# A change to a kernel

A Trainium2 kernel in Tile for eight cores. Each change is traced through the code before it is run; then its result is given, and at the end why.

## The inputs

From the reference program:

~~~python
kernel_name = 'mk_flamingo_gated_d1_seqx_r8_f7473f'
~~~

The reference program's inputs, by name, type and shape, before any split over the cores:

~~~text
x: bfloat16 [8, 256, 128]
ctx_512: bfloat16 [8, 64, 64]
g_xattn: bfloat16 [1]
g_ffn: bfloat16 [1]
L0_xattn_Wk: bfloat16 [128, 128]
L0_xattn_bk: bfloat16 [128]
L0_xattn_Wq: bfloat16 [128, 128]
L0_xattn_bq: bfloat16 [128]
L0_xattn_Wv: bfloat16 [128, 128]
L0_xattn_bv: bfloat16 [128]
L0_xattn_Wck: bfloat16 [64, 128]
L0_xattn_bck: bfloat16 [128]
L0_xattn_Wcq: bfloat16 [128, 128]
L0_xattn_bcq: bfloat16 [128]
L0_xattn_Wcv: bfloat16 [64, 128]
L0_xattn_bcv: bfloat16 [128]
L0_xattn_Wp: bfloat16 [128, 128]
L0_xattn_bp: bfloat16 [128]
L0_ffn_Wr: bfloat16 [128, 8]
L0_ffn_br: bfloat16 [8]
L0_ffn_ln_g: bfloat16 [128]
L0_ffn_ln_b: bfloat16 [128]
L0_ffn_W1: bfloat16 [8, 128, 512]
L0_ffn_b1: bfloat16 [8, 512]
L0_ffn_W2: bfloat16 [8, 512, 128]
L0_ffn_b2: bfloat16 [8, 128]
~~~

## The kernel

This version passes the check below.

~~~python
import numpy as np
from concourse import bass, mybir
F32, F16, B16 = mybir.dt.float32, mybir.dt.float16, mybir.dt.bfloat16
AF, OP = mybir.ActivationFunctionType, mybir.AluOpType
EPS = 1e-5
EPS2 = EPS * EPS / (1.0 + EPS)
CLN = float((1.0 + EPS) ** -0.5)
SHIFT = 4.0
SCALE = float(1.0 / np.sqrt(8.0))
ET = mybir.EngineType
BRANCH = [ET.PE, ET.Activation, ET.DVE, ET.Pool, ET.SP]
ALL_OK = 128
DVE_EXPERTS = (1, 3, 5, 7)
def input_shard_spec():
    s = ("core_a", "core_b", "hbm")
    return {"x": (s, None, None), "ctx_512": (s, None, None)}
def kernel(tc, ins, outs):
    from contextlib import ExitStack
    nc = tc.nc
    V, S, G, T = nc.vector, nc.scalar, nc.gpsimd, nc.tensor
    out = outs[0]
    var = (np.arange(128) // 8) % 4
    cf = np.zeros((128, 32), np.float32)
    for j in range(4):
        cf[:, j] = var == j
    cf[:, 4] = (var == 0) | (var == 1)
    cf[:, 5] = (var == 2) | (var == 3)
    for r in range(4):
        for p in range(2):
            cf[:, 17 + 2 * r + p] = (np.arange(128) // 32 == r) & (var % 2 == p)
        cf[:, 25 + r] = np.arange(128) // 32 == r
    cf[:, 8:16] = np.arange(8)[None]
    cf[:, 16] = -SHIFT
    c16 = np.eye(128, dtype=np.float16)
    thr = np.empty((128, 2, 32), np.float32)
    for t in range(2):
        thr[:, t, 0:16] = (2.0**-15 * (np.arange(128) + 128 * t + 1))[:, None]
        thr[:, t, 16:32] = 2.0**-15 * 64
    thr_d = nc.inline_tensor(thr, name="thr")
    cf_d = nc.inline_tensor(cf, name="cf")
    id32_d = nc.inline_tensor(np.eye(128, dtype=np.float32), name="id32")
    c16_d = nc.inline_tensor(c16, name="c16")
    W = {k: ins["L0_xattn_" + k] for k in ("Wk", "Wq", "Wv", "Wck", "Wcq", "Wcv", "Wp")}
    bia = {k: ins["L0_xattn_" + k] for k in ("bk", "bq", "bv", "bck", "bcq", "bcv", "bp")}
    Fn = {k: ins["L0_ffn_" + k] for k in ("Wr", "br", "ln_g", "ln_b", "W1", "b1", "W2", "b2")}
    with ExitStack() as es:
        cp = es.enter_context(tc.sbuf_pool(name="const", bufs=1))
        wk = es.enter_context(tc.sbuf_pool(name="work", bufs=2))
        pp = es.enter_context(tc.sbuf_pool(name="probs", bufs=16))
        hp = es.enter_context(tc.sbuf_pool(name="hid", bufs=6))
        sl = es.enter_context(tc.sbuf_pool(name="slow", bufs=1))
        ps = es.enter_context(tc.psum_pool(name="ps", bufs=4))
        pa = es.enter_context(tc.psum_pool(name="pa", bufs=1))
        pe = es.enter_context(tc.psum_pool(name="pe", bufs=2))
        def load(eng, shape, dtype, src, name):
            t = cp.tile(shape, dtype, name=name)
            eng.dma_start(out=t[:], in_=src)
            return t
        SY = nc.sync
        rows = cp.tile([6, 128], B16, name="rows")
        rb = cp.tile([1, 384], B16, name="rb")
        def row(eng, i, n):
            eng.dma_start(out=rows[i : i + 1, :], in_=n[:].unsqueeze(0))
        ms = tc.manual_schedule()
        ms.__enter__()
        x_sb = load(SY, [128, 2, 128], B16, ins["x"][0].rearrange("(t p) c -> p t c", p=128), "x_sb")
        k16 = load(S, [128, 128], F16, c16_d[:, :], "k16")
        row(G, 0, bia["bq"])
        wkk = load(SY, [128, 128], B16, W["Wk"][:, :], "wk")
        cst = load(S, [128, 32], F32, cf_d[:, :], "cst")
        row(G, 1, bia["bk"])
        wq = load(SY, [128, 128], B16, W["Wq"][:, :], "wq")
        row(G, 2, bia["bcq"])
        half = cp.tile([128, 2], F32, name="half")
        V.memset(half[:, 0:1], -0.5)
        V.memset(half[:, 1:2], 0.5)
        zf = cp.tile([128, 512], F16, name="zf")
        V.memset(zf[:], 0.0)
        warm = cp.tile([1, 2], F32, name="warm")
        S.activation(warm[:, 0:1], zf[0:1, 0:1], AF.Exp)
        ctx = load(S, [64, 64], B16, ins["ctx_512"][0], "ctx")
        wcq = load(SY, [128, 128], B16, W["Wcq"][:, :], "wcq")
        wck = load(S, [64, 128], B16, W["Wck"][:, :], "wck")
        row(G, 3, bia["bck"])
        wv = load(SY, [128, 128], B16, W["Wv"][:, :], "wv")
        wcv = load(S, [64, 128], B16, W["Wcv"][:, :], "wcv")
        gg = cp.tile([128, 2], B16, name="gg")
        id16 = k16[:]
        onec = cp.tile([128, 1], F16, name="onec")
        V.memset(onec[:], 1.0)
        ones = cp.tile([1, 128], F16, name="ones")
        V.memset(ones[:], 1.0)
        va = cp.tile([128, 2, 16, 9], F16, name="va")
        V.memset(va[:], 1.0)
        vcx = cp.tile([128, 4, 2, 2, 9], F16, name="vcx")
        V.memset(vcx[:], 0.0)
        V.memset(vcx[0:64, :, :, 0, 8:9], 1.0)
        V.memset(vcx[64:128, :, :, 1, 8:9], 1.0)
        zrow = cp.tile([1, 32, 9], B16, name="zrow")
        V.memset(zrow[:], 0.0)
        V.memset(zrow[:, :, 8:9], 1e-30)
        zrow = zrow[:].rearrange("p h d -> p (h d)")
        def warmup(dst, n):
            for _ in range(n):
                T.matmul(dst, zf[:, 0:128], zf[:], start=True, stop=True, skip_group_check=True)
        f_ps = ps.tile([128, 512], F32, name="f_ps", tag="s")
        warmup(f_ps[:], 8)
        st = cp.tile([128, 2, 6], F32, name="st")
        mv = [cp.tile([128, 2], F32, name=f"mv{t}") for t in range(2)]
        rs = [cp.tile([128, 2], F32, name=f"rs{t}") for t in range(2)]
        xn = [cp.tile([128, 128], F16, name=f"xn{t}") for t in range(2)]
        xnT = cp.tile([128, 256], F16, name="xnT")
        for t in range(2):
            V.bn_stats(st[:, t, :], x_sb[:, t, :])
            V.bn_aggr(mv[t][:], st[:, t, :])
            V.tensor_scalar(rs[t][:, 1:2], mv[t][:, 1:2], EPS, None, OP.add)
            G.tensor_tensor(rs[t][:, 0:1], rs[t][:, 1:2], half[:, 0:1], OP.pow)
        rT_ps = pe.tile([128, 6], F32, name="rT_ps", tag="y")
        T.matmul(rT_ps[:, 0:4], rows[0:4, :], id16[0:4, 0:4], start=True, stop=True)
        rowsT = cp.tile([128, 6], F32, name="rowsT")
        S.copy(rowsT[:, 0:4], rT_ps[:, 0:4])
        qmb = cp.tile([128, 2, 4, 128], F16, name="qmb")
        qm = [qmb[:, t] for t in range(2)]
        kT = cp.tile([128, 128], F16, name="kT")
        km = [cp.tile([128, 4, 128], F16, name=f"km{t}") for t in range(2)]
        qcm = cp.tile([128, 2, 256], F16, name="qcm")
        kcm = cp.tile([128, 8, 64], F16, name="kcm")
        for t in range(2):
            V.tensor_scalar(xn[t][:], x_sb[:, t, :], mv[t][:, 0:1], rs[t][:, 0:1], OP.subtract, OP.mult)
        def xpose(t):
            xT_ps = ps.tile([128, 128], F32, name=f"xT_ps{t}", tag="s")
            T.matmul(xT_ps[:], xn[t][:], id16, start=True, stop=True)
            S.copy(xnT[:, t * 128 : t * 128 + 128], xT_ps[:])
        def proj_qk(t):
            c = slice(t * 128, t * 128 + 128)
            if t == 0:
                q_ps = ps.tile([128, 128], F32, name="q_ps", tag="s")[:]
                k_ps = ps.tile([128, 128], F32, name="k_ps", tag="s")[:]
            else:
                q_ps, k_ps = A[1][:, 0:128], A[1][:, 128:256]
            T.matmul(q_ps, wq[:], xnT[:, c], start=True, stop=True, skip_group_check=True)
            T.matmul(k_ps, wkk[:], xnT[:, c], start=True, stop=True, skip_group_check=True)
            if t == 0:
                S.activation(kT[:], k_ps, AF.Identity, bias=rowsT[:, 1:2])
            return q_ps, k_ps
        def kmask(t, k_ps):
            V.scalar_tensor_tensor(
                km[t][:], k_ps.unsqueeze(1).to_broadcast([128, 4, 128]), rowsT[:, 1:2],
                cst[:, 25:29].unsqueeze(2).to_broadcast([128, 4, 128]), OP.add, OP.mult,
            )
        def qmask(t, q_ps):
            V.scalar_tensor_tensor(
                qm[t], q_ps.unsqueeze(1).to_broadcast([128, 4, 128]), rowsT[:, 0:1],
                cst[:, 0:4].unsqueeze(2).to_broadcast([128, 4, 128]), OP.add, OP.mult,
            )
        A = [pa.tile([128, 512], F32, name=f"A{t}") for t in range(2)]
        Y = [a[:, 0:288].rearrange("p (h d) -> p h d", d=9) for a in A]
        X2 = [a[:, 256:384] for a in A]
        xpose(0)
        q0_ps, k0_ps = proj_qk(0)
        qmask(0, q0_ps)
        kmask(0, k0_ps)
        xpose(1)
        cT_ps = pe.tile([64, 64], F32, name="cT_ps", tag="y")
        T.matmul(cT_ps[:], ctx[:], id16[0:64, 0:64], start=True, stop=True)
        ctxT = cp.tile([64, 2, 64], B16, name="ctxT")
        S.copy(ctxT[:], cT_ps[:].unsqueeze(1).to_broadcast([64, 2, 64]))
        G.dma_start(out=rb[:, 0:128], in_=bia["bv"][:].unsqueeze(0))
        G.dma_start(out=gg[:, 0:1], in_=ins["g_xattn"][:].unsqueeze(0).to_broadcast([128, 1]))
        G.dma_start(out=rb[:, 128:256], in_=bia["bcv"][:].unsqueeze(0))
        G.dma_start(out=gg[:, 1:2], in_=ins["g_ffn"][:].unsqueeze(0).to_broadcast([128, 1]))
        G.dma_start(out=rb[:, 256:384], in_=bia["bp"][:].unsqueeze(0))
        pbm = cp.tile([128, 4, 8, 8], F16, name="pbm")
        G.memset(pbm[:], 0.0)
        row2 = cp.tile([2, 128], B16, name="row2")
        SY.dma_start(out=row2[0:1, :], in_=Fn["ln_g"][:].unsqueeze(0))
        SY.dma_start(out=row2[1:2, :], in_=Fn["ln_b"][:].unsqueeze(0))
        b2r = load(G, [8, 128], B16, Fn["b2"][:, :], "b2r")
        wp = load(SY, [128, 128], B16, W["Wp"][:, :], "wp")
        wr = load(SY, [128, 8], B16, Fn["Wr"][:, :], "wr")
        brb = load(SY, [128, 8], B16, Fn["br"][:].unsqueeze(0).to_broadcast([128, 8]), "brb")
        id32 = load(SY, [128, 128], F32, id32_d[:, :], "id32")
        thr_sb = load(SY, [128, 2, 32], F32, thr_d[:, :, :], "thr_sb")
        b1r = load(SY, [8, 512], B16, Fn["b1"][:, :], "b1r")
        w1 = cp.tile([128, 8, 512], B16, name="w1")
        w2 = cp.tile([128, 8, 4, 128], B16, name="w2")
        for a in range(0, 8, 4):
            SY.dma_start(out=w1[:, a : a + 4, :], in_=Fn["W1"][a : a + 4].rearrange("e d f -> d e f"))
            SY.dma_start(
                out=w2[:, a : a + 4, :, :], in_=Fn["W2"][a : a + 4].rearrange("e (p c) d -> p e c d", c=4)
            )
        def proj_kc():
            kc_ps = pe.tile([128, 64], F32, name="kc_ps", tag="y")
            T.matmul(kc_ps[:], wck[:], ctxT[:, 0, :], start=True, stop=True)
            V.scalar_tensor_tensor(
                kcm[:], kc_ps[:].unsqueeze(1).to_broadcast([128, 8, 64]), rowsT[:, 3:4],
                cst[:, 17:25].unsqueeze(2).to_broadcast([128, 8, 64]), OP.add, OP.mult,
            )
        def proj_qc():
            qc_ps = A[0][:, 0:256]
            T.matmul(qc_ps, wcq[:], xnT[:], start=True, stop=True)
            return qc_ps
        def qcmask(t, qc_ps):
            c = slice(t * 128, t * 128 + 128)
            V.scalar_tensor_tensor(
                qcm[:, :, c], qc_ps[:, c].unsqueeze(1).to_broadcast([128, 2, 128]), rowsT[:, 2:3],
                cst[:, 4:6].unsqueeze(2).to_broadcast([128, 2, 128]), OP.add, OP.mult,
            )
        def proj_v(kb):
            v_ps = pe.tile([128, 128], F32, name="v_ps", tag="y")
            T.matmul(v_ps[:], ones[:], rb[:, 0:128], start=True, stop=False)
            T.matmul(v_ps[:], xnT[:, kb * 128 : kb * 128 + 128], wv[:], start=False, stop=True)
            V.tensor_copy(va[:, kb, :, 0:8], v_ps[:].rearrange("p (h d) -> p h d", d=8))
        def proj_vc():
            vc_ps = pe.tile([128, 128], F32, name="vc_ps", tag="y")
            T.matmul(vc_ps[:], ones[:], rb[:, 128:256], start=True, stop=False)
            T.matmul(vc_ps[:], ctxT[:].rearrange("c a k -> c (a k)"), wcv[:], start=False, stop=True)
            vcv = vc_ps[:].rearrange("p (ra s d) -> p ra s d", s=2, d=8)
            for s in range(2):
                pr = slice(64 * s, 64 * s + 64)
                V.tensor_copy(vcx[pr, :, :, s, 0:8].rearrange("p r a d -> p (r a) d"), vcv[pr, :, s, :])
        def soft(s_ps):
            p = pp.tile([128, 512], F16, name="p", tag="p")
            S.activation(p[:], s_ps[:], AF.Exp, bias=cst[:, 16:17], scale=SCALE)
            return p
        def sp_first():
            banks = [ps.tile([128, 512], F32, name="s_ps", tag="s") for _ in LO]
            for s_ps in banks:
                warmup(s_ps[:], 1)
            for r, s_ps in zip(LO, banks):
                g = slice(32 * r, 32 * r + 32)
                T.matmul(s_ps[:], kT[g, :], qm[0][g, :, :].rearrange("p j q -> p (j q)"), start=True, stop=True)
            res = [soft(s_ps) for s_ps in banks]
            for p in res:
                diag(p)
            return res
        def sp(t, kb, rr, dummy=0):
            res = []
            for r in rr:
                s_ps = ps.tile([128, 512], F32, name="s_ps", tag="s")
                warmup(s_ps[:], dummy)
                T.matmul(s_ps[:], km[kb][:, r, :], qm[t].rearrange("p j q -> p (j q)"), start=True, stop=True)
                res.append(soft(s_ps))
            return res
        def cpr(t):
            res = []
            for rr in ((0, 1), (2, 3)):
                s_ps = ps.tile([128, 512], F32, name="s_ps", tag="s")
                for i, r in enumerate(rr):
                    T.matmul(
                        s_ps[:, 256 * i : 256 * i + 256],
                        kcm[:, 2 * r : 2 * r + 2, :].rearrange("p a k -> p (a k)"),
                        qcm[:, :, t * 128 : t * 128 + 128],
                        start=True, stop=True,
                    )
                p = pp.tile([128, 512], F16, name="p", tag="p")
                S.activation(p[:], s_ps[:], AF.Exp, bias=cst[:, 16:17], scale=SCALE)
                res.append(p)
            return res
        def yzero(t):
            T.matmul(A[t][:, 0:288], ones[:], zrow, start=True, stop=False, skip_group_check=True)
        def pv_self(t, kb, r, p):
            for j in range(4):
                T.matmul(
                    Y[t][:, 4 * r + j, :], p[:, j * 128 : j * 128 + 128], va[:, kb, 4 * r + j, :],
                    start=False, stop=False, skip_group_check=True,
                )
        def pv_cross(t, P):
            for r in range(4):
                for a in range(2):
                    i = 16 + 4 * r + 2 * a
                    o = 256 * (r % 2) + 128 * a
                    T.matmul(
                        Y[t][:, i : i + 2, :], P[r // 2][:, o : o + 128], vcx[:, r, a, :, :],
                        start=False, stop=False, skip_group_check=True,
                    )
        def ynorm_a(t):
            rz = wk.tile([128, 32], F32, name="rz")
            V.reciprocal(rz[:], Y[t][:, :, 8])
            return rz
        ok = cp.tile([128, 2, 32], F16, name="ok")
        def flag(t, rz):
            w = wk.tile([128, 32], F32, name="w")
            V.tensor_tensor(w[:], rz[:], thr_sb[:, t, :], OP.mult)
            V.scalar_tensor_tensor(ok[:, t, :], rz[:], 1.0 / 6e4, w[:], OP.is_ge, OP.is_gt)
        def ynorm_b(t, rz):
            yn = wk.tile([128, 2, 128], F16, name="yn")
            V.tensor_tensor(
                yn[:].rearrange("p s (h d) -> p (s h) d", d=8), Y[t][:, :, 0:8],
                rz[:].unsqueeze(2).to_broadcast([128, 32, 8]), OP.mult,
            )
            return yn
        kept = {}
        def keep(t, name, shape, dtype):
            if (t, name) not in kept:
                kept[t, name] = cp.tile(shape, dtype, name=f"{name}_{t}")
            return kept[t, name]
        def ytrans(t, yn):
            T.matmul(A[t][:, 0:128], yn[:, 0, :], id16, start=True, stop=False, skip_group_check=True)
            T.matmul(A[t][:, 0:128], yn[:, 1, :], id16, start=False, stop=False, skip_group_check=True)
            for lhsT, rhs in ((id16, x_sb[:, t, :]), (ones[:], bpt[:])):
                T.matmul(X2[t], lhsT, rhs, start=False, stop=False, skip_group_check=True)
            yT = keep(t, "yT", [128, 128], F16)
            if t == 0:
                V.tensor_scalar(yT[:], A[t][:, 0:128], th[:, 0:1], None, OP.mult)
            else:
                S.activation(yT[:], A[t][:, 0:128], AF.Copy, scale=th[:, 0:1])
            return yT
        def yproj(t, yT):
            T.matmul(X2[t], yT[:], wp[:], start=False, stop=False, skip_group_check=True)
        def norm_a(t):
            s6 = keep(t, "s6", [128, 6], F32)
            m2 = keep(t, "m2", [128, 2], F32)
            V.bn_stats(s6[:], X2[t])
            V.bn_aggr(m2[:], s6[:])
            ve = keep(t, "ve", [128, 2], F32)
            V.tensor_scalar(ve[:, 0:1], m2[:, 1:2], EPS2, None, OP.add)
            V.tensor_scalar(ve[:, 1:2], m2[:, 1:2], EPS, None, OP.add)
            r2 = keep(t, "r2", [128, 1], F32)
            r1 = keep(t, "r1", [128, 2], F32)
            G.tensor_tensor(r2[:], ve[:, 0:1], half[:, 0:1], OP.pow)
            G.tensor_tensor(r1[:, 0:1], ve[:, 1:2], half[:, 0:1], OP.pow)
            G.tensor_tensor(r1[:, 1:2], ve[:, 0:1], half[:, 1:2], OP.pow)
            rho = keep(t, "rho", [128, 1], F32)
            G.tensor_tensor(rho[:], r1[:, 0:1], r1[:, 1:2], OP.mult)
            return m2, r2, rho
        def zcalc(t, m2, r2):
            z = keep(t, "z", [128, 128], F32)
            V.tensor_scalar(z[:], X2[t], m2[:, 0:1], r2[:], OP.subtract, OP.mult)
            return z
        def zpose(t, z, z_ps=None):
            z_ps = ps.tile([128, 136], F32, name="z_ps", tag="s") if z_ps is None else z_ps
            T.transpose(z_ps[:, 0:128], z[:], id32[:])
            hT = keep(t, "hT", [128, 128], F16)
            zT = keep(t, "zT", [128, 128], F32)
            if t == 0:
                V.tensor_scalar(hT[:], z_ps[:, 0:128], lng[:], lnT[:, 1:2], OP.mult, OP.add)
            else:
                S.activation(hT[:], z_ps[:, 0:128], AF.Identity, bias=lnT[:, 1:2], scale=lng[:])
            S.copy(zT[:], z_ps[:, 0:128])
            return hT, z_ps, zT
        def zlog(z_ps, zT):
            lg_ps = z_ps[:, 128:136]
            T.matmul(lg_ps, zT[:], wr32[:], start=True, stop=True, skip_group_check=True)
            return lg_ps
        def route(t, lg_ps, rho):
            lg = keep(t, "lg", [128, 8], F32)
            V.scalar_tensor_tensor(lg[:], lg_ps, rho[:], brb[:], OP.mult, OP.add)
            mx = keep(t, "mx", [128, 8], F32)
            V.max(mx[:], lg[:])
            return lg, mx
        def route_i(t, lg, mx):
            ix = keep(t, "ix", [128, 8], mybir.dt.uint32)
            nm = keep(t, "nm", [128, 2], F32)
            V.tensor_scalar(nm[:, 0:1], mx[:, 0:1], -1.0, None, OP.mult)
            V.max_index(ix[:], mx[:], lg[:])
            ex = keep(t, "ex", [128, 8], F32)
            sm = keep(t, "sm", [128, 1], F32)
            S.activation(ex[:], lg[:], AF.Exp, bias=nm[:, 0:1], accum_out=sm[:])
            return ix, nm, sm
        def route_g(t, ix, nm, sm, fill=lambda: None):
            V.tensor_copy(nm[:, 1:2], ix[:, 0:1])
            gt = keep(t, "gt", [128, 2], F32)
            V.reciprocal(gt[:, 0:1], sm[:])
            fill()
            V.tensor_scalar(gt[:, 1:2], gt[:, 0:1], th[:, 1:2], None, OP.mult)
            return nm, gt
        def route_m(t, nm, gt):
            gm = keep(t, "gm", [128, 8], F16)
            V.tensor_scalar(gm[:], cst[:, 8:16], nm[:, 1:2], gt[:, 1:2], OP.is_equal, OP.mult)
            return gm
        def bias2(t, gm):
            gT_ps = A[t][0:8, 128:256]
            T.matmul(gT_ps, gm[:], id16, start=False, stop=False, skip_group_check=True)
            gmT = wk.tile([8, 128], F16, name="gmT")
            S.copy(gmT[:], gT_ps)
            return gmT
        def bias2b(t, gmT):
            T.matmul(X2[t], gmT[:], b2c[:], start=False, stop=False, skip_group_check=True)
        U, H = {}, {}
        def up(t, e, hT):
            if (t, e) not in U:
                U[t, e] = ps.tile([128, 4, 128], F32, name="u", tag="s")
            u = U[t, e]
            for c in range(4):
                T.matmul(u[:, c, :], w1[:, e, c:512:4], hT[:], start=True, stop=True)
        def relu(t, e, cs=range(4)):
            u = U[t, e]
            if (t, e) not in H:
                H[t, e] = hp.tile([128, 4, 128], F16, name="h", tag="h")
            h = H[t, e]
            if e in DVE_EXPERTS:
                V.tensor_tensor(h[:], u[:], nb16[:, :, e].unsqueeze(2).to_broadcast([128, 4, 128]), OP.max)
            else:
                for c in cs:
                    S.activation(h[:, c, :], u[:, c, :], AF.Relu, bias=b1T[:, c, e : e + 1])
        def down(t, e, ye):
            h = H[t, e]
            for c in range(4):
                T.matmul(
                    ye[:, e % 4, :], h[:, c, :], w2[:, e, c, :], start=c == 0, stop=c == 3, skip_group_check=True
                )
        def gate_a(t, hf, ye, gm, eng=V):
            ym = wk.tile([128, 4, 128], F16, name="ym")
            eng.tensor_tensor(
                ym[:], ye[:], gm[:, 4 * hf : 4 * hf + 4].unsqueeze(2).to_broadcast([128, 4, 128]), OP.mult
            )
            y2 = wk.tile([128, 2, 128], F16, name="y2")
            G.tensor_tensor(y2[:], ym[:, 0:2, :], ym[:, 2:4, :], OP.add)
            y1 = wk.tile([128, 128], F16, name="y1")
            G.tensor_tensor(y1[:], y2[:, 0, :], y2[:, 1, :], OP.add)
            return y1
        def gate_b(t, y1):
            T.matmul(X2[t], id16, y1[:], start=False, stop=False, skip_group_check=True)
        def gate_c(ye, gm, e):
            ym = wk.tile([128, 2, 128], F16, name="ymh")
            V.tensor_tensor(
                ym[:], ye[:, e % 4 : e % 4 + 2, :], gm[:, e : e + 2].unsqueeze(2).to_broadcast([128, 2, 128]), OP.mult
            )
            return ym
        def gate_d(t, ym):
            for e in range(2):
                T.matmul(X2[t], id16, ym[:, e, :], start=False, stop=False, skip_group_check=True)
        def newye():
            return pe.tile([128, 4, 128], F32, name="ye", tag="y")
        def fin(t):
            ot = cp.tile([128, 128], B16, name=f"ot{t}")
            S.copy(ot[:], X2[t])
            return ot
        def diag(p):
            pv = p[:].rearrange("p (h q) -> p h q", h=4)
            G.affine_select(pv, pv, [[0, 4], [1, 128]], OP.is_ge, 0.0, base=0, channel_multiplier=-1)
        def slow():
            sa, sb, sc = (U[0, e][:].rearrange("p c q -> p (c q)") for e in (1, 2, 3))
            yf = sl.tile([128, 2, 2, 128], F16, name="yf")
            mask = sl.tile([128, 2, 256], F32, name="mask")
            V.memset(mask[:], 0.0)
            for t in range(2):
                G.affine_select(
                    mask[:, t, :], mask[:, t, :], [[-1, 256]], OP.is_ge, -1e30, base=128 * t, channel_multiplier=1
                )
            with tc.For_i(0, 2) as t:
                qs = sl.tile([128, 4, 128], F16, name="qs")
                V.tensor_copy(qs[:].unsqueeze(1), qmb[:, bass.ds(t, 1), :, :])
                qcs = sl.tile([128, 2, 128], F16, name="qcs")
                V.tensor_copy(qcs[:], qcm[:, :, bass.ds(t * 128, 128)])
                with tc.For_i(0, 4) as r:
                    sm = sl.tile([128, 4, 256], F32, name="sm")
                    for jj, bank in enumerate((sa, sb)):
                        for j in range(2):
                            for kb in range(2):
                                o = 256 * j + 128 * kb
                                T.matmul(
                                    bank[:, o : o + 128], qs[:, 2 * jj + j, :],
                                    km[kb][:, bass.ds(r, 1), :].rearrange("p o k -> p (o k)"),
                                    start=True, stop=True, skip_group_check=True,
                                )
                        V.tensor_tensor(
                            sm[:, 2 * jj : 2 * jj + 2, :], bank.rearrange("p (j k) -> p j k", j=2),
                            mask[:, bass.ds(t, 1), :].to_broadcast([128, 2, 256]), OP.add,
                        )
                    for a in range(2):
                        T.matmul(
                            sa[:, 128 * a : 128 * a + 128], qcs[:, a, :],
                            kcm[:, bass.ds(2 * r, 2), :].rearrange("p a k -> p (a k)"),
                            start=True, stop=True, skip_group_check=True,
                        )
                    cv = sa[:, 0:256].rearrange("p (j k) -> p j k", j=4)
                    m = sl.tile([128, 8], F32, name="m")
                    V.reduce_max(m[:, 0:4], sm[:], axis=mybir.AxisListType.X)
                    V.reduce_max(m[:, 4:8], cv, axis=mybir.AxisListType.X)
                    V.tensor_tensor(sm[:], sm[:], m[:, 0:4].unsqueeze(2).to_broadcast([128, 4, 256]), OP.subtract)
                    sx = sl.tile([128, 4, 64], F32, name="sx")
                    V.tensor_tensor(sx[:], cv, m[:, 4:8].unsqueeze(2).to_broadcast([128, 4, 64]), OP.subtract)
                    pw = sl.tile([128, 4, 256], F16, name="pw")
                    px = sl.tile([128, 4, 64], F16, name="px")
                    S.activation(pw[:], sm[:], AF.Exp, scale=SCALE)
                    S.activation(px[:], sx[:], AF.Exp, scale=SCALE)
                    y_ps = sc[:, 0:72].rearrange("p (h d) -> p h d", d=9)
                    T.matmul(sc[:, 0:72], ones[:], zrow[:, 0:72], start=True, stop=False, skip_group_check=True)
                    for kb in range(3):
                        n = 4 if kb < 2 else 2
                        for j in range(n):
                            src = (
                                pw[:, j, kb * 128 : kb * 128 + 128]
                                if kb < 2
                                else px[:, 2 * j : 2 * j + 2, :].rearrange("p a k -> p (a k)")
                            )
                            T.matmul(
                                sb[:, 128 * j : 128 * j + 128], src, id16, start=True, stop=True, skip_group_check=True
                            )
                        pt = sl.tile([128, 4, 128], F16, name="pt")
                        S.copy(pt[:, 0:n, :], sb[:, 0 : 128 * n].rearrange("p (j q) -> p j q", j=n))
                        for j in range(n):
                            dst, rhs = (
                                (y_ps[:, j, :], va[:, kb, bass.ds(4 * r + j, 1), :].rearrange("p o d -> p (o d)"))
                                if kb < 2
                                else (y_ps[:, 4 + 2 * j : 6 + 2 * j, :], vcx[:, bass.ds(r, 1), j, :, :].rearrange("p o s d -> p (o s) d"))
                            )
                            T.matmul(dst, pt[:, j, :], rhs, start=False, stop=False, skip_group_check=True)
                    rx = sl.tile([128, 8], F32, name="rx")
                    V.reciprocal(rx[:], y_ps[:, :, 8])
                    for i in range(2):
                        V.tensor_tensor(
                            yf[:, bass.ds(t, 1), i, bass.ds(32 * r, 32)].rearrange("p o (h d) -> p (o h) d", d=8),
                            y_ps[:, 4 * i : 4 * i + 4, 0:8],
                            rx[:, 4 * i : 4 * i + 4].unsqueeze(2).to_broadcast([128, 4, 8]), OP.mult,
                        )
            for t in range(2):
                yproj(t, ytrans(t, yf[:, t]))
            n = norm_a(0)
            h0, *zz = zpose(0, zcalc(0, *n[:2]), sa[:, 0:136])
            route_i(0, *route(0, zlog(*zz), n[2]))
            for e in range(4):
                up(0, e, h0)
            relu(0, 0)
            relu(0, 1)
        LO, HI = (0, 1), (2, 3)
        P0 = sp_first()
        proj_kc()
        qc_ps = proj_qc()
        P0 += sp(0, 0, HI)
        qcmask(0, qc_ps)
        q1_ps, k1_ps = proj_qk(1)
        every = [cp.tile([n, 8, 2, 128], B16, name=f"every{i}") for i, n in enumerate((64, 32, 32))]
        qmask(1, q1_ps)
        kmask(1, k1_ps)
        for p in P0[2:]:
            diag(p)
        wr32 = cp.tile([128, 8], F32, name="wr32")
        G.tensor_copy(wr32[:], wr[:])
        C0 = cpr(0)
        qcmask(1, qc_ps)
        proj_v(0)
        proj_vc()
        th = cp.tile([128, 2], F32, name="th")
        S.activation(th[:], gg[:], AF.Tanh)
        bpt = cp.tile([1, 128], F16, name="bpt")
        V.tensor_scalar(bpt[:], rb[:, 256:384], th[0:1, 0:1], None, OP.mult)
        P11 = sp(1, 1, LO, dummy=1)
        yzero(0)
        for r in LO:
            pv_self(0, 0, r, P0[r])
        P11 += sp(1, 1, HI)
        for p in P11:
            diag(p)
        lnT = cp.tile([128, 2], F32, name="lnT")
        l_ps = pe.tile([128, 34], F32, name="l_ps", tag="y")
        ln_ps, b1_ps = l_ps[:, 0:2], l_ps[:, 2:34].rearrange("p (c e) -> p c e", c=4)
        T.matmul(ln_ps, row2[:], id16[0:2, 0:2], start=True, stop=True, skip_group_check=True)
        for c in range(4):
            T.matmul(b1_ps[:, c, :], b1r[:, c:512:4], id16[0:8, 0:8], start=True, stop=True, skip_group_check=True)
        for r in HI:
            pv_self(0, 0, r, P0[r])
        pv_cross(0, C0)
        P10 = sp(1, 0, LO)
        yzero(1)
        V.tensor_copy(lnT[:], ln_ps)
        b1T = cp.tile([128, 4, 8], F32, name="b1T")
        V.tensor_copy(b1T[:], b1_ps)
        rz0 = ynorm_a(0)
        yn0 = ynorm_b(0, rz0)
        nb16 = cp.tile([128, 4, 8], F16, name="nb16")
        V.tensor_scalar(nb16[:], b1T[:], -1.0, None, OP.mult)
        V.tensor_copy(pbm[:].rearrange("p c e k -> p c (e k)")[:, :, 0:64:9], b1T[:])
        lng = cp.tile([128, 1], F32, name="lng")
        V.tensor_scalar(lng[:], lnT[:, 0:1], CLN, None, OP.mult)
        proj_v(1)
        flag(0, rz0)
        yT0 = ytrans(0, yn0)
        P10 += sp(1, 0, HI[:1])
        yproj(0, yT0)
        n0 = norm_a(0)
        P10 += sp(1, 0, HI[1:])
        for r in LO:
            pv_self(1, 1, r, P11[r])
        C1 = cpr(1)
        cc = es.enter_context(
            tc.collective(replica_groups=[list(range(8))], shared_outs=[e[:] for e in every], sems=3)
        )
        for r in HI:
            pv_self(1, 1, r, P11[r])
        for r in LO:
            pv_self(1, 0, r, P10[r])
        b2f_ps = pe.tile([8, 192], F32, name="b2f_ps", tag="y")
        b2_ps, f_ps = b2f_ps[:, 0:128], b2f_ps[0:1, 128:192]
        T.matmul(b2_ps, id16[0:8, 0:8], b2r[:], start=True, stop=False, skip_group_check=True)
        def corr(es_):
            for e in es_:
                for c in range(4):
                    T.matmul(b2_ps, pbm[:, c, e, :], w2[:, e, c, :], start=False, stop=False, skip_group_check=True)
        corr(DVE_EXPERTS[:1])
        z0 = zcalc(0, *n0[:2])
        hT0, *zz = zpose(0, z0)
        for r in HI:
            pv_self(1, 0, r, P10[r])
        pv_cross(1, C1)
        rz1 = ynorm_a(1)
        corr(DVE_EXPERTS[1:2])
        up(0, 0, hT0)
        corr(DVE_EXPERTS[2:])
        yn1 = ynorm_b(1, rz1)
        flag(1, rz1)
        relu(0, 0, range(2))
        yT1 = ytrans(1, yn1)
        lg0 = zlog(*zz)
        T.matmul(f_ps, onec[:], ok[:].rearrange("p t h -> p (t h)"), start=False, stop=False, skip_group_check=True)
        up(0, 1, hT0)
        rt = route(0, lg0, n0[2])
        relu(0, 0, range(2, 4))
        fi = cp.tile([1, 1], mybir.dt.int32, name="fi")
        V.tensor_reduce(fi[:], f_ps, mybir.AxisListType.X, OP.min)
        yproj(1, yT1)
        ri = route_i(0, *rt)
        relu(0, 1)
        up(0, 2, hT0)
        up(0, 3, hT0)
        b2c = cp.tile([8, 128], F16, name="b2c")
        S.copy(b2c[:], b2_ps)
        count = nc.values_load(fi[:], engines=BRANCH, min_val=0, max_val=128)
        with tc.If(count < ALL_OK, preferred_fallthrough_block=False):
            slow()
        n1 = norm_a(1)
        relu(0, 2)
        ye = newye()
        down(0, 0, ye)
        relu(0, 3)
        down(0, 1, ye)
        up(0, 4, hT0)
        relu(0, 4)
        z1 = zcalc(1, *n1[:2])
        up(0, 5, hT0)
        relu(0, 5)
        down(0, 2, ye)
        up(0, 6, hT0)
        down(0, 3, ye)
        hT1, *zz = zpose(1, z1)
        up(0, 7, hT0)
        relu(0, 7)
        relu(0, 6)
        ye2 = newye()
        down(0, 4, ye2)
        down(0, 5, ye2)
        lg1 = zlog(*zz)
        g0 = route_g(0, *ri)
        up(1, 0, hT1)
        relu(1, 0)
        rt = route(1, lg1, n1[2])
        gm0 = route_m(0, *g0)
        down(0, 7, ye2)
        down(0, 6, ye2)
        ym0a = gate_a(0, 0, ye, gm0)
        ri = route_i(1, *rt)
        up(1, 1, hT1)
        up(1, 2, hT1)
        relu(1, 1)
        gmT0 = bias2(0, gm0)
        relu(1, 2)
        up(1, 3, hT1)
        down(1, 0, ye := newye())
        up(1, 4, hT1)
        g1 = route_g(1, *ri, fill=lambda: relu(1, 3))
        bias2b(0, gmT0)
        down(1, 1, ye)
        relu(1, 4)
        up(1, 5, hT1)
        ym0b = gate_a(0, 1, ye2, gm0)
        gm1 = route_m(1, *g1)
        gate_b(0, ym0a)
        down(1, 2, ye)
        up(1, 6, hT1)
        relu(1, 5)
        relu(1, 6)
        down(1, 3, ye)
        up(1, 7, hT1)
        ym2 = gate_a(1, 0, ye, gm1)
        gmT1 = bias2(1, gm1)
        ye2 = newye()
        down(1, 4, ye2)
        gate_b(0, ym0b)
        o0 = fin(0)
        cc.remote_dma_broadcast_einops(
            every[0][:], o0[:].rearrange_multi_partition("(p t) f -> p t f", t=2), remote_sem=cc.sems[0],
            repeat="R p t f -> S p R t f",
        )
        relu(1, 7)
        down(1, 5, ye2)
        bias2b(1, gmT1)
        ya = gate_c(ye2, gm1, 4)
        ye3 = newye()
        down(1, 6, ye3)
        down(1, 7, ye3)
        gate_b(1, ym2)
        gate_d(1, ya)
        gate_d(1, gate_c(ye3, gm1, 6))
        o1 = fin(1)
        for i in range(2):
            cc.remote_dma_broadcast_einops(
                every[1 + i][:], o1[64 * i : 64 * i + 64].rearrange_multi_partition("(p t) f -> p t f", t=2),
                remote_sem=cc.sems[1 + i], repeat="R p t f -> S p R t f",
            )
        for i, (eng, lo, n) in enumerate(((SY, 0, 128), (SY, 128, 64), (S, 192, 64))):
            cc.wait_inc(cc.sems[i], 16, acquire=[every[i][:]])
            eng.dma_start(out=out[:, lo : lo + n, :].rearrange("r (p t) c -> p r t c", t=2), in_=every[i][:])
        ms.__exit__(None, None, None)
~~~

## The check

Each version is built for the chip and then run in the instruction-level simulator with its race detector on. The run must end, and the outputs must be finite and agree with the reference within bounds. A version can fail by a data race, a semaphore race, a deadlock, NaN or inf, wrong values, a read of memory that it has not written, or a refusal by the build. The simulator fills memory that was never written with NaN and refuses most reads of bytes that still belong to an earlier tile. Tile gives a tile its slot at its first write; tiles of one tag take their slots in the order in which the code first writes them, while other ready work may be reordered; a deadlock over slots is found when the kernel is built.

## Change 1, to the kernel above

~~~diff
--- before.py
+++ after.py
@@ -31,6 +31,7 @@
         cf[:, 25 + r] = np.arange(128) // 32 == r
     cf[:, 8:16] = np.arange(8)[None]
     cf[:, 16] = -SHIFT
+    cf[:, 29:32] = (EPS2, EPS, EPS2)
     c16 = np.eye(128, dtype=np.float16)
     thr = np.empty((128, 2, 32), np.float32)
     for t in range(2):
@@ -71,9 +72,9 @@
         row(G, 1, bia["bk"])
         wq = load(SY, [128, 128], B16, W["Wq"][:, :], "wq")
         row(G, 2, bia["bcq"])
-        half = cp.tile([128, 2], F32, name="half")
-        V.memset(half[:, 0:1], -0.5)
-        V.memset(half[:, 1:2], 0.5)
+        half = cp.tile([128, 3], F32, name="half")
+        V.memset(half[:, 0:2], -0.5)
+        V.memset(half[:, 2:3], 0.5)
         zf = cp.tile([128, 512], F16, name="zf")
         V.memset(zf[:], 0.0)
         warm = cp.tile([1, 2], F32, name="warm")
@@ -313,20 +314,17 @@
             m2 = keep(t, "m2", [128, 2], F32)
             V.bn_stats(s6[:], X2[t])
             V.bn_aggr(m2[:], s6[:])
-            ve = keep(t, "ve", [128, 2], F32)
-            V.tensor_scalar(ve[:, 0:1], m2[:, 1:2], EPS2, None, OP.add)
-            V.tensor_scalar(ve[:, 1:2], m2[:, 1:2], EPS, None, OP.add)
-            r2 = keep(t, "r2", [128, 1], F32)
-            r1 = keep(t, "r1", [128, 2], F32)
-            G.tensor_tensor(r2[:], ve[:, 0:1], half[:, 0:1], OP.pow)
-            G.tensor_tensor(r1[:, 0:1], ve[:, 1:2], half[:, 0:1], OP.pow)
-            G.tensor_tensor(r1[:, 1:2], ve[:, 0:1], half[:, 1:2], OP.pow)
+            ve = keep(t, "ve", [128, 3], F32)
+            V.tensor_tensor(ve[:], m2[:, 1:2].to_broadcast([128, 3]), cst[:, 29:32], OP.add)
+            r3 = keep(t, "r3", [128, 3], F32)
+            G.tensor_tensor(r3[:], ve[:], half[:], OP.pow)
+            r2 = r3[:, 0:1]
             rho = keep(t, "rho", [128, 1], F32)
-            G.tensor_tensor(rho[:], r1[:, 0:1], r1[:, 1:2], OP.mult)
+            G.tensor_tensor(rho[:], r3[:, 1:2], r3[:, 2:3], OP.mult)
             return m2, r2, rho
         def zcalc(t, m2, r2):
             z = keep(t, "z", [128, 128], F32)
-            V.tensor_scalar(z[:], X2[t], m2[:, 0:1], r2[:], OP.subtract, OP.mult)
+            V.tensor_scalar(z[:], X2[t], m2[:, 0:1], r2, OP.subtract, OP.mult)
             return z
         def zpose(t, z, z_ps=None):
             z_ps = ps.tile([128, 136], F32, name="z_ps", tag="s") if z_ps is None else z_ps
@@ -384,27 +382,36 @@
             u = U[t, e]
             for c in range(4):
                 T.matmul(u[:, c, :], w1[:, e, c:512:4], hT[:], start=True, stop=True)
-        def relu(t, e, cs=range(4)):
+        def relu(t, e, cs=range(4), eng=None):
             u = U[t, e]
             if (t, e) not in H:
                 H[t, e] = hp.tile([128, 4, 128], F16, name="h", tag="h")
             h = H[t, e]
-            if e in DVE_EXPERTS:
-                V.tensor_tensor(h[:], u[:], nb16[:, :, e].unsqueeze(2).to_broadcast([128, 4, 128]), OP.max)
+            eng = eng or (V if e in DVE_EXPERTS else S)
+            if e in DVE_EXPERTS and eng is G:
+                for c in cs:
+                    G.tensor_scalar(h[:, c, :], u[:, c, :], nb32[:, c, e : e + 1], None, OP.max)
+            elif e in DVE_EXPERTS:
+                eng.tensor_tensor(h[:], u[:], nb16[:, :, e].unsqueeze(2).to_broadcast([128, 4, 128]), OP.max)
             else:
                 for c in cs:
-                    S.activation(h[:, c, :], u[:, c, :], AF.Relu, bias=b1T[:, c, e : e + 1])
+                    if eng is S:
+                        S.activation(h[:, c, :], u[:, c, :], AF.Relu, bias=b1T[:, c, e : e + 1])
+                    else:
+                        eng.tensor_scalar(h[:, c, :], u[:, c, :], b1T[:, c, e : e + 1], 0.0, OP.add, OP.max)
         def down(t, e, ye):
             h = H[t, e]
             for c in range(4):
                 T.matmul(
                     ye[:, e % 4, :], h[:, c, :], w2[:, e, c, :], start=c == 0, stop=c == 3, skip_group_check=True
                 )
-        def gate_a(t, hf, ye, gm, eng=V):
+        def gate_a(t, hf, ye, gm, late=False):
             ym = wk.tile([128, 4, 128], F16, name="ym")
-            eng.tensor_tensor(
+            V.tensor_tensor(
                 ym[:], ye[:], gm[:, 4 * hf : 4 * hf + 4].unsqueeze(2).to_broadcast([128, 4, 128]), OP.mult
             )
+            return ym if late else add_a(ym)
+        def add_a(ym):
             y2 = wk.tile([128, 2, 128], F16, name="y2")
             G.tensor_tensor(y2[:], ym[:, 0:2, :], ym[:, 2:4, :], OP.add)
             y1 = wk.tile([128, 128], F16, name="y1")
@@ -562,6 +569,8 @@
         yn0 = ynorm_b(0, rz0)
         nb16 = cp.tile([128, 4, 8], F16, name="nb16")
         V.tensor_scalar(nb16[:], b1T[:], -1.0, None, OP.mult)
+        nb32 = cp.tile([128, 4, 8], F32, name="nb32")
+        G.tensor_scalar(nb32[:], b1T[:], -1.0, None, OP.mult)
         V.tensor_copy(pbm[:].rearrange("p c e k -> p c (e k)")[:, :, 0:64:9], b1T[:])
         lng = cp.tile([128, 1], F32, name="lng")
         V.tensor_scalar(lng[:], lnT[:, 0:1], CLN, None, OP.mult)
@@ -630,67 +639,70 @@
         relu(0, 4)
         z1 = zcalc(1, *n1[:2])
         up(0, 5, hT0)
-        relu(0, 5)
+        relu(0, 5, eng=G)
         down(0, 2, ye)
         up(0, 6, hT0)
+        relu(0, 6, eng=V)
         down(0, 3, ye)
         hT1, *zz = zpose(1, z1)
         up(0, 7, hT0)
         relu(0, 7)
-        relu(0, 6)
         ye2 = newye()
         down(0, 4, ye2)
-        down(0, 5, ye2)
-        lg1 = zlog(*zz)
-        g0 = route_g(0, *ri)
+        down(0, 6, ye2)
         up(1, 0, hT1)
         relu(1, 0)
+        lg1 = zlog(*zz)
+        down(0, 5, ye2)
+        g0 = route_g(0, *ri)
         rt = route(1, lg1, n1[2])
         gm0 = route_m(0, *g0)
+        up(1, 1, hT1)
         down(0, 7, ye2)
-        down(0, 6, ye2)
-        ym0a = gate_a(0, 0, ye, gm0)
+        ym0a = gate_a(0, 0, ye, gm0, late=True)
         ri = route_i(1, *rt)
-        up(1, 1, hT1)
         up(1, 2, hT1)
         relu(1, 1)
         gmT0 = bias2(0, gm0)
         relu(1, 2)
         up(1, 3, hT1)
+        relu(1, 3, eng=G)
+        ym0a = add_a(ym0a)
         down(1, 0, ye := newye())
         up(1, 4, hT1)
-        g1 = route_g(1, *ri, fill=lambda: relu(1, 3))
+        g1 = route_g(1, *ri)
         bias2b(0, gmT0)
         down(1, 1, ye)
         relu(1, 4)
         up(1, 5, hT1)
         ym0b = gate_a(0, 1, ye2, gm0)
         gm1 = route_m(1, *g1)
-        gate_b(0, ym0a)
+        relu(1, 5)
         down(1, 2, ye)
         up(1, 6, hT1)
-        relu(1, 5)
         relu(1, 6)
         down(1, 3, ye)
+        gate_b(0, ym0a)
         up(1, 7, hT1)
-        ym2 = gate_a(1, 0, ye, gm1)
+        relu(1, 7)
         gmT1 = bias2(1, gm1)
+        ym2 = gate_a(1, 0, ye, gm1, late=True)
         ye2 = newye()
         down(1, 4, ye2)
+        down(1, 5, ye2)
+        bias2b(1, gmT1)
         gate_b(0, ym0b)
         o0 = fin(0)
         cc.remote_dma_broadcast_einops(
             every[0][:], o0[:].rearrange_multi_partition("(p t) f -> p t f", t=2), remote_sem=cc.sems[0],
             repeat="R p t f -> S p R t f",
         )
-        relu(1, 7)
-        down(1, 5, ye2)
-        bias2b(1, gmT1)
         ya = gate_c(ye2, gm1, 4)
         ye3 = newye()
         down(1, 6, ye3)
         down(1, 7, ye3)
-        gate_b(1, ym2)
+        for e in range(4):
+            T.matmul(X2[1], id16, ym2[:, e, :], start=False, stop=False, skip_group_check=True)
         gate_d(1, ya)
         gate_d(1, gate_c(ye3, gm1, 6))
         o1 = fin(1)
~~~

### Trace

1. The hunks, in order:
 - `cf[:, 29:32]` gains three constants.
 - `half` grows from two columns to three.
 - `norm_a` merges its adds and pows into `ve`, `r3` of [128, 3], and `zcalc` takes `r2` as an AP.
 - `relu` gains `eng`, with branches for G and V.
 - `gate_a` splits off `add_a`.
 - A new `nb32` is written on G.
 - The tail is reordered: `relu(0, 5, eng=G)`, `relu(0, 6, eng=V)`, `relu(1, 3, eng=G)`, late adds, and `ym2` summed by four matmuls. Tags touched include "h" (6 slots), "s" (4), "y" (2) and `ym` (2).

2. Constants. Do columns 29 to 31 of `cf` collide with earlier contents? The last loop writes `25 + r` with r to 3, so 28 is the highest used, and `qmask`, `kmask`, `kcm` and `qcmask` read within 0 to 28. The columns are free, and `cst` arrives by one DMA of all 32, long before `norm_a`.

3. `half`. Columns 0 and 1 hold -0.5 and column 2 holds 0.5. The early read `half[:, 0:1]` for `rs` still sees -0.5. In `norm_a`, `ve` is (var+EPS2, var+EPS, var+EPS2), so `r3` is (r2, (var+EPS)^-0.5, (var+EPS2)^0.5). `rho` multiplies columns 1 and 2, the same product as before. `m2[:, 1:2].to_broadcast([128, 3])` and `cst[:, 29:32]` are both SBUF inputs from partition 0, so their quadrants agree. The G pow reads only SBUF.

4. `zcalc`. `r2 = r3[:, 0:1]` is already an AP, so dropping `[:]` leaves a [128, 1] fp32 scalar. `slow()` passes `n[:2]` through the same path, and `keep` gives the same tiles. That closes.

5. `nb32`. `G.tensor_scalar(nb32[:], b1T[:], -1.0, None, OP.mult)` reads `b1T`, an SBUF tile that `V.tensor_copy(b1T[:], b1_ps)` wrote a few lines earlier. Both operands are in SBUF, and all 32 columns are written before the first `relu(..., eng=G)`.

6. `relu` with `eng=V` for expert 6. Expert 6 is not in `DVE_EXPERTS`, so `eng.tensor_scalar(h[:, c, :], u[:, c, :], b1T[:, c, e:e+1], 0.0, OP.add, OP.max)` runs four times. It computes max(u+b, 0), equal to the Relu. One PSUM tensor input on VectorE, a pointer scalar in SBUF and an fp16 SBUF output are legal.

7. `relu` with `eng=G` for experts 5 and 3. For (0, 5) the test `e in DVE_EXPERTS and eng is G` holds, and for c = 0 to 3 the emitted line is `G.tensor_scalar(h[:, c, :], u[:, c, :], nb32[:, c, e : e + 1], None, OP.max)`. Where does `u` live? `U[t, e] = ps.tile([128, 4, 128], F32, name="u", tag="s")`, and `ps = es.enter_context(tc.psum_pool(name="ps", bufs=4))`. The tile is 4×128×4 = 2048 bytes per partition, one whole PSUM bank, written by the matmuls in `up`. The source operand of a GpSimd instruction is therefore in PSUM.

8. Is that allowed? The Trainium skill's PSUM page lists GpSimdE as able neither to read nor to write PSUM, and states that any GpSimd op with a PSUM operand fails the back end's verifier. Does anything copy `u` to SBUF first? No line between `up(0, 5, hT0)` and `relu(0, 5, eng=G)` does; `u = U[t, e]` is used directly. Does some engine chooser move the instruction? The engine is `G = nc.gpsimd`, named explicitly, not `nc.any`. Elsewhere G computes only on SBUF tiles, among them `half`, `ve`, `r3`, `rho`, `ym`, `y2`, masks, `p`, `wr32`, `nb32`. This is the first G access to PSUM, and `relu(1, 3, eng=G)` repeats it. It is traced unconditionally, outside `tc.If`.

9. Remaining places: the "h" slots. First writes run (0,0), (0,1), (0,2), (0,3), (0,4), (0,5) on slots 0 to 5. (0,6) takes the slot of (0,0) and (0,7) that of (0,1), both read by `down` already. (1,0) takes that of (0,2), after `down(0, 2, ye)`. (1,1) takes (0,3)'s and (1,2) takes (0,4)'s, both downed. (1,3) follows `down(0, 5, ye2)`. (1,6) takes (1,0)'s slot after `down(1, 0, ...)`, and (1,7) takes (1,1)'s after `down(1, 1, ye)`. No cycle.

10. Tag "s". From z_ps of half 0: z0, u00, u01, u02, u03, u04, u05, u06, z1, u07, u10, u11, u12, u13 and so on. In printed order u10 comes after the relu of u05, and u11 after the relu of u06. u12 comes after `route(1, lg1, ...)`, the last reader of z1, which precedes `up(1, 2, hT1)`. u17 comes after the relu of u13. It closes.

11. Tags "y" and `ym`. `down(1, 0, ye := newye())` needs the first `ye` read by `gate_a(0, 0, ..., late=True)`, printed earlier. The next `ye2` needs `gate_a(0, 1, ...)`, earlier. `ye3` needs `gate_a(1, 0, ...)`, earlier. `ym` writes are ym0a, ym0b, ym2: the third waits for `add_a(ym0a)`, printed before it. `ym2` is then read by four identity matmuls into X2[1], the same sum over four experts, and is not overwritten afterwards, since `gate_c` uses `ymh`.

12. Order of the half-1 accumulation. `bias2(1)` writes `A[1][0:8, 128:256]`, the same region and flags as before, and `bias2b(1)` follows `gmT1`. `fin(1)` comes after all `gate_d`. `cc.sems` use is unchanged.

13. Weighing. The arithmetic, slot order and accumulations close. What stands is the PSUM operand `u[:, c, :]` on `G.tensor_scalar`, certain on every schedule and met while the kernel is built, before any simulated instruction. The forecast is a refusal by the build.

Verdict before the run: the build refuses it (chance of passing: 3 in 100).

### Result

The version was refused by the build.

~~~text
ValueError: I-758 (InstTensorScalarPtr): ins[0], tensor 'u_752', is in PSUM, which the Pool engine (nc.gpsimd) cannot read or write, and the compiler refuses it. Issue this instruction on nc.vector or nc.scalar, or give it a tensor in SBUF
~~~

## Trying a fix

Steps 7 and 8 found it: `u_752`, `ins[0]` of the message, is the PSUM tile `u` that `G.tensor_scalar` reads for (0, 5). The repair gives both G calls, (1, 3) included, back to VectorE, which reads PSUM, and drops the unusable branch and `nb32`.

~~~diff
--- before.py
+++ after.py
@@ -389,8 +389,5 @@
             h = H[t, e]
             eng = eng or (V if e in DVE_EXPERTS else S)
-            if e in DVE_EXPERTS and eng is G:
-                for c in cs:
-                    G.tensor_scalar(h[:, c, :], u[:, c, :], nb32[:, c, e : e + 1], None, OP.max)
-            elif e in DVE_EXPERTS:
+            if e in DVE_EXPERTS:
                 eng.tensor_tensor(h[:], u[:], nb16[:, :, e].unsqueeze(2).to_broadcast([128, 4, 128]), OP.max)
             else:
@@ -570,6 +567,4 @@
         nb16 = cp.tile([128, 4, 8], F16, name="nb16")
         V.tensor_scalar(nb16[:], b1T[:], -1.0, None, OP.mult)
-        nb32 = cp.tile([128, 4, 8], F32, name="nb32")
-        G.tensor_scalar(nb32[:], b1T[:], -1.0, None, OP.mult)
         V.tensor_copy(pbm[:].rearrange("p c e k -> p c (e k)")[:, :, 0:64:9], b1T[:])
         lng = cp.tile([128, 1], F32, name="lng")
@@ -640,5 +635,5 @@
         z1 = zcalc(1, *n1[:2])
         up(0, 5, hT0)
-        relu(0, 5, eng=G)
+        relu(0, 5)
         down(0, 2, ye)
         up(0, 6, hT0)
@@ -667,5 +662,5 @@
         relu(1, 2)
         up(1, 3, hT1)
-        relu(1, 3, eng=G)
+        relu(1, 3)
         ym0a = add_a(ym0a)
         down(1, 0, ye := newye())
~~~

Both calls now take `V.tensor_tensor` with `nb16`, the form experts 1 and 7 already use, so no Pool instruction names a PSUM tile. The first writes keep their printed order, and each reused slot of "h", "s", "y" and `ym` has its last reader printed earlier, so no cycle over slots appears. The remaining risk is a second fault hidden by the refusal, in the merged `norm_a` or the reordered tail; both close on recount. Chance of passing: 90 in 100.

The patched version passed the check.

The run confirms that the build accepts the kernel and the check passes once no Pool instruction reads `u`; the patched version was not run on a chip. The patch cures the fault and gives up the Pool part of the change, the relus of experts 5 and 3. `eng=V` for expert 6, `norm_a` and the late adds stay, passed together, none tested alone. No printed call still passes `eng=G`.

## Why change 1 failed

The deciding rule is in the message, and the Trainium skill's page "PSUM — Partial Sum Buffer" states it too: the Pool engine can neither read nor write PSUM. Before the change, `relu` had no `eng` parameter. It sent experts in `DVE_EXPERTS` to V and the others to S, and both engines may read PSUM, while Pool was given SBUF tiles only.

On a chip. The build refuses this version, so no program exists and nothing reaches a chip.

The trace in hindsight. The forecast was right, for the right cause. Step 7 decided it, finding that `u` comes from `psum_pool`; step 8 closed the two ways out, an SBUF copy and an engine chooser, and cited the rule.

The refusal settles only the operand, since the failing version never ran. The patched version keeps the printed order of steps 9 to 12 and passed, so the check found no second fault in the lines it keeps.

To carry over. When a change moves an instruction to `nc.gpsimd`, trace each tensor operand back to the pool that allocated it; a tile from `psum_pool`, such as a matmul output, cannot be a Pool operand.
